# First hand-synchronised Bass version of the fused layer: layernorm, blocked gated delta-rule attention and top-2 expert FFN, with semaphores across five engines

A Trainium2 kernel in raw Bass, reviewed for correctness before it was run.

## The reference

~~~python
import numpy as np
import jax
import jax.numpy as jnp
def _softmax(x, axis=-1):
    return jax.nn.softmax(x, axis=axis)
def _gelu(x):
    return jax.nn.gelu(x, approximate=True)
def _silu(x):
    return jax.nn.silu(x)
def _sigmoid(x):
    return jax.nn.sigmoid(x)
def _layernorm(x, axis=-1, eps=1e-05):
    m = jnp.mean(x, axis=axis, keepdims=True)
    v = jnp.var(x, axis=axis, keepdims=True)
    return (x - m) / jnp.sqrt(v + eps)
def _scatter_add(tgt, idx, src, axis=0):
    return tgt.at[idx].add(src)
def _segment_sum(src, seg, n):
    return jax.ops.segment_sum(src, seg, n)
kernel_name = 'mk_prb_d1_jaxref_r8_66dc09'
def setup_inputs(seed: int=0):
    np.random.seed(seed)
    _w = jnp.asarray
    def _L0_attn_setup():
        import jax, jax.numpy as jnp
        import numpy as np
        LN_EPS = 1e-05
        def _rmsnorm(x, w):
            eps = jnp.finfo(x.dtype).eps
            return x * jax.lax.rsqrt(jnp.mean(x * x, axis=-1, keepdims=True) + eps) * w
        def _layernorm(x, w, b):
            mu = jnp.mean(x, axis=-1, keepdims=True)
            var = jnp.mean((x - mu) ** 2, axis=-1, keepdims=True)
            return (x - mu) * jax.lax.rsqrt(var + LN_EPS) * w + b
        def _gated_delta_rule_scan(q, k, v, lam_h, beta_h):
            B, L, H, d = q.shape
            qT = jnp.moveaxis(q, 1, 0)
            kT = jnp.moveaxis(k, 1, 0)
            vT = jnp.moveaxis(v, 1, 0)
            lam = lam_h[None, :, None, None]
            beta = beta_h[None, :, None, None]
            def step(S, inp):
                q_t, k_t, v_t = inp
                S = S * lam
                err = v_t - jnp.einsum('bhk,bhkv->bhv', k_t, S)
                S = S + beta * (k_t[..., :, None] * err[..., None, :])
                o_t = jnp.einsum('bhk,bhkv->bhv', q_t, S)
                return (S, o_t)
            S0 = jnp.zeros((B, H, d, d), dtype=q.dtype)
            _, o = jax.lax.scan(step, S0, (qT, kT, vT))
            return jnp.moveaxis(o, 0, 1)
        def _apan_forward(x, W, k_norm_w, o_norm_w, o_norm_b, eta_raw, lam_logit):
            B, L, D = x.shape
            H = eta_raw.shape[0]
            d = D // H
            lam = jax.nn.sigmoid(lam_logit)
            eta = jnp.tanh(eta_raw)
            x_act = x
            static_out = x_act @ W.T
            k = _rmsnorm(x_act.reshape(B, L, H, d), k_norm_w)
            q = k
            v_neg = -static_out.reshape(B, L, H, d)
            beta_neg = -(eta * (1.0 - lam) / d)
            o_dyn = _gated_delta_rule_scan(q, k, v_neg, lam, beta_neg)
            return _layernorm(static_out + o_dyn.reshape(B, L, D), o_norm_w, o_norm_b)
        key = jax.random.key(seed)
        k0, k1 = jax.random.split(key)
        B, L, D, H = (4, 256, 128, 16)
        x = jax.random.normal(k0, (B, L, D), dtype=jnp.float32)
        W = jax.random.normal(k1, (D, D), dtype=jnp.float32) / np.sqrt(D)
        k_norm_w = jnp.ones((D // H,), dtype=jnp.float32)
        o_norm_w = jnp.ones((D,), dtype=jnp.float32)
        o_norm_b = jnp.zeros((D,), dtype=jnp.float32)
        eta_raw = jnp.full((H,), float(np.arctanh(0.5)), dtype=jnp.float32)
        lam_logit = jnp.full((H,), float(np.log(0.99 / 0.01)), dtype=jnp.float32)
        return {'x': x, 'W': W, 'k_norm_w': k_norm_w, 'o_norm_w': o_norm_w, 'o_norm_b': o_norm_b, 'eta_raw': eta_raw, 'lam_logit': lam_logit}
    _L0_attn_in = _L0_attn_setup()
    def _L0_ffn_setup():
        import jax, jax.numpy as jnp
        import numpy as np
        TOP_K = 2
        def _mlp(x, w_fc, w_proj):
            return jnp.square(jax.nn.relu(x @ w_fc.T)) @ w_proj.T
        key = jax.random.key(seed)
        ks = jax.random.split(key, 6)
        B, S, D, E = (4, 256, 128, 8)
        d_ff = 4 * D
        x = jax.random.normal(ks[0], (B, S, D), dtype=jnp.float32)
        router_w = jax.random.normal(ks[1], (E, D), dtype=jnp.float32) * 0.02
        w_fc = jax.random.normal(ks[2], (E, d_ff, D), dtype=jnp.float32) * 0.02
        w_proj = jax.random.normal(ks[3], (E, D, d_ff), dtype=jnp.float32) * 0.02
        shared_fc = jax.random.normal(ks[4], (d_ff, D), dtype=jnp.float32) * 0.02
        shared_proj = jax.random.normal(ks[5], (D, d_ff), dtype=jnp.float32) * 0.02
        return {'x': x, 'router_w': router_w, 'w_fc': w_fc, 'w_proj': w_proj, 'shared_fc': shared_fc, 'shared_proj': shared_proj}
    _L0_ffn_in = _L0_ffn_setup()
    _d = {'L0_attn_x': _L0_attn_in['x'], 'L0_attn_W': _L0_attn_in['W'], 'L0_attn_k_norm_w': _L0_attn_in['k_norm_w'], 'L0_attn_o_norm_w': _L0_attn_in['o_norm_w'], 'L0_attn_o_norm_b': _L0_attn_in['o_norm_b'], 'L0_attn_eta_raw': _L0_attn_in['eta_raw'], 'L0_attn_lam_logit': _L0_attn_in['lam_logit'], 'L0_ffn_router_w': _L0_ffn_in['router_w'], 'L0_ffn_w_fc': _L0_ffn_in['w_fc'], 'L0_ffn_w_proj': _L0_ffn_in['w_proj'], 'L0_ffn_shared_fc': _L0_ffn_in['shared_fc'], 'L0_ffn_shared_proj': _L0_ffn_in['shared_proj']}
    _x0 = _d['L0_attn_x']
    _d['L0_attn_x'] = jax.random.normal(jax.random.fold_in(jax.random.key(seed), 1), (4, 1024, 128), dtype=_x0.dtype)
    del _x0
    return _d
def reference(L0_attn_x, L0_attn_W, L0_attn_k_norm_w, L0_attn_o_norm_w, L0_attn_o_norm_b, L0_attn_eta_raw, L0_attn_lam_logit, L0_ffn_router_w, L0_ffn_w_fc, L0_ffn_w_proj, L0_ffn_shared_fc, L0_ffn_shared_proj):
    def _L0_attn_ref(x, W, k_norm_w, o_norm_w, o_norm_b, eta_raw, lam_logit):
        import jax, jax.numpy as jnp
        import numpy as np
        LN_EPS = 1e-05
        def _rmsnorm(x, w):
            eps = jnp.finfo(x.dtype).eps
            return x * jax.lax.rsqrt(jnp.mean(x * x, axis=-1, keepdims=True) + eps) * w
        def _layernorm(x, w, b):
            mu = jnp.mean(x, axis=-1, keepdims=True)
            var = jnp.mean((x - mu) ** 2, axis=-1, keepdims=True)
            return (x - mu) * jax.lax.rsqrt(var + LN_EPS) * w + b
        def _gated_delta_rule_scan(q, k, v, lam_h, beta_h):
            B, L, H, d = q.shape
            qT = jnp.moveaxis(q, 1, 0)
            kT = jnp.moveaxis(k, 1, 0)
            vT = jnp.moveaxis(v, 1, 0)
            lam = lam_h[None, :, None, None]
            beta = beta_h[None, :, None, None]
            def step(S, inp):
                q_t, k_t, v_t = inp
                S = S * lam
                err = v_t - jnp.einsum('bhk,bhkv->bhv', k_t, S)
                S = S + beta * (k_t[..., :, None] * err[..., None, :])
                o_t = jnp.einsum('bhk,bhkv->bhv', q_t, S)
                return (S, o_t)
            S0 = jnp.zeros((B, H, d, d), dtype=q.dtype)
            _, o = jax.lax.scan(step, S0, (qT, kT, vT))
            return jnp.moveaxis(o, 0, 1)
        def _apan_forward(x, W, k_norm_w, o_norm_w, o_norm_b, eta_raw, lam_logit):
            B, L, D = x.shape
            H = eta_raw.shape[0]
            d = D // H
            lam = jax.nn.sigmoid(lam_logit)
            eta = jnp.tanh(eta_raw)
            x_act = x
            static_out = x_act @ W.T
            k = _rmsnorm(x_act.reshape(B, L, H, d), k_norm_w)
            q = k
            v_neg = -static_out.reshape(B, L, H, d)
            beta_neg = -(eta * (1.0 - lam) / d)
            o_dyn = _gated_delta_rule_scan(q, k, v_neg, lam, beta_neg)
            return _layernorm(static_out + o_dyn.reshape(B, L, D), o_norm_w, o_norm_b)
        return _apan_forward(x, W, k_norm_w, o_norm_w, o_norm_b, eta_raw, lam_logit)
    def _L0_ffn_ref(x, router_w, w_fc, w_proj, shared_fc, shared_proj):
        import jax, jax.numpy as jnp
        import numpy as np
        TOP_K = 2
        def _mlp(x, w_fc, w_proj):
            return jnp.square(jax.nn.relu(x @ w_fc.T)) @ w_proj.T
        B, S, D = x.shape
        E = router_w.shape[0]
        T = B * S
        flat = x.reshape(T, D)
        logits = flat @ router_w.T
        probs = jax.nn.softmax(logits.astype(jnp.float32), axis=-1)
        topk_p, topk_i = jax.lax.top_k(probs, TOP_K)
        topk_w = (topk_p / jnp.maximum(topk_p.sum(-1, keepdims=True), 1e-09)).astype(flat.dtype)
        combine = jnp.zeros((T, E), dtype=flat.dtype)
        combine = combine.at[jnp.arange(T)[:, None], topk_i].add(topk_w)
        out = jnp.zeros_like(flat)
        for e in range(E):
            out = out + _mlp(flat, w_fc[e], w_proj[e]) * combine[:, e:e + 1]
        out = out + _mlp(flat, shared_fc, shared_proj)
        return out.reshape(B, S, D)
    x = L0_attn_x
    xn = _layernorm(x, axis=-1)
    x = x + _L0_attn_ref(xn, L0_attn_W, L0_attn_k_norm_w, L0_attn_o_norm_w, L0_attn_o_norm_b, L0_attn_eta_raw, L0_attn_lam_logit) + _L0_ffn_ref(xn, L0_ffn_router_w, L0_ffn_w_fc, L0_ffn_w_proj, L0_ffn_shared_fc, L0_ffn_shared_proj)
    return x
_drawn_inputs = setup_inputs
def setup_inputs(seed=0):
    import zlib
    import numpy as np
    out = dict(_drawn_inputs(seed))
    spreads = {'L0_attn_k_norm_w': (1.0, 0.6),
     'L0_attn_o_norm_w': (1.0, 0.2),
     'L0_attn_o_norm_b': (0.0, 0.1),
     'L0_attn_eta_raw': (0.5493061542510986, 0.6),
     'L0_attn_lam_logit': (4.595119953155518, 0.6)}
    factors = {'L0_ffn_router_w': 4.625,
     'L0_ffn_w_fc': 4.43,
     'L0_ffn_w_proj': 4.065,
     'L0_ffn_shared_fc': 3.125,
     'L0_ffn_shared_proj': 2.856}
    for name, (base, spread) in spreads.items():
        noise = np.random.default_rng([zlib.crc32(name.encode()), seed]).standard_normal(out[name].shape)
        drawn = base * np.exp(spread * noise) if base else spread * noise
        out[name] = jnp.asarray(drawn.astype(out[name].dtype))
    for name, factor in factors.items():
        out[name] = (out[name] * factor).astype(out[name].dtype)
    return out
~~~

## The kernel

A first version; none has passed the check yet.

The kernel keeps the whole layer on chip. It normalises the input, transposes the activations and keys, and turns the delta-rule scan into blocks of 16 steps that are solved by forward substitution on per-head Gram products. A loop over 32 token tiles then carries a block-diagonal state `R` per batch, while eight routed experts and the shared expert run on TensorE and ScalarE between the state updates. Each kind of event has its own semaphore, and `xn`, `tmp` and the PSUM tensors are reused once their first contents are dead.

~~~python
import numpy as np
import concourse.bass as bass
import concourse.mybir as mybir
F32 = mybir.dt.float32
ALU = mybir.AluOpType
ACT = mybir.ActivationFunctionType
AX = mybir.AxisListType
P = 128
B, L, D, H = 4, 1024, 128, 16
HD = D // H
E, FF = 8, 512
SH = E
FC = FF // P
TB = 16
TS = 2 * TB
NT = L // TS
NB = L // TB
LN_EPS = 1e-5
RMS_EPS = float(np.finfo(np.float32).eps)
class Count:
    def __init__(self, sem):
        self.sem, self.n = sem, 0
    def up(self, ins):
        ins.then_inc(self.sem, 1)
        self.n += 1
        return self.n
def build(nc, x, wT, knw, onw, onb, eta, lam, rwT, fcT, pjT, out):
    from contextlib import ExitStack
    with ExitStack() as ctx:
        def sb(name, shape, dt=F32):
            return ctx.enter_context(nc.sbuf_tensor(name, shape, dt))
        def sem(name):
            return ctx.enter_context(nc.semaphore(name))
        xs = sb("xs", [P, NT, D])
        xn = sb("xn", [P, NT, D])
        kn = sb("kn", [P, NT, D])
        tmp = sb("tmp", [P, NT * D])
        xnT = sb("xnT", [P, NT, P])
        KT = sb("KT", [P, TB, B * NB])
        GY = sb("GY", [P, TB, 2, B * NB])
        U = [tmp[:, NT * D // 2 + 2 * D * i:NT * D // 2 + 2 * D * (i + 1)].rearrange("p (r d) -> p r d", r=2) for i in range(2)]
        w_sb = sb("w_sb", [P, D])
        rw_sb = sb("rw_sb", [P, E])
        knw_sb = sb("knw_sb", [P, HD])
        onw_sb = sb("onw_sb", [P, D])
        onb_sb = sb("onb_sb", [P, D])
        eta_sb = sb("eta_sb", [P, 1])
        lam_sb = sb("lam_sb", [P, 1])
        fc_sb = [sb(f"fc{e}", [P, FF]) for e in range(E + 1)]
        pj_sb = [sb(f"pj{e}", [P, FC, D]) for e in range(E + 1)]
        ident = sb("ident", [P, P])
        same = sb("same", [P, P])
        headsum = sb("headsum", [P, TB, P])
        decay = sb("decay", [P, P])
        powr = sb("powr", [P, TB + 1])
        cpow = sb("cpow", [P, TB + 1])
        small = sb("small", [P, 8])
        keyw = sb("keyw", [P, 2 * B + 1, D])
        keywT = sb("keywT", [P, 2, P])
        half = sb("half", [P, 2])
        st = sb("st", [P, 4, NT])
        ks = sb("ks", [P, 2, NT * H])
        fac = sb("fac", [P, NT, H])
        pr = sb("pr", [P, NT, E])
        pa = sb("pa", [P, NT, E])
        pb = sb("pb", [P, NT, E])
        rank = sb("rank", [P, E])
        comb = sb("comb", [P, NT, E])
        KP = [sb(f"KP{i}", [P, TB - 1, NB]) for i in range(2)]
        R = sb("R", [P, B, D])
        YS = [sb(f"YS{i}", [P, P]) for i in range(2)]
        GS = [sb(f"GS{i}", [P, P]) for i in range(2)]
        KM = [xn[:, 8 * i:8 * i + 8, :] for i in range(2)]
        G0 = [sb(f"G0{i}", [P, D]) for i in range(2)]
        hr = [xn[:, 16 + 4 * i:20 + 4 * i, :].rearrange("p i d -> p (i d)") for i in range(2)]
        hs = [xn[:, 24 + 4 * i:28 + 4 * i, :].rearrange("p i d -> p (i d)") for i in range(2)]
        yb = sb("yb", [P, D])
        yst = sb("yst", [P, 6])
        ymv = sb("ymv", [P, 4])
        ysd = sb("ysd", [P, 1])
        acc = sb("acc", [P, 2, D])
        yo = [sb(f"yo{i}", [P, D]) for i in range(2)]
        ps = [ctx.enter_context(nc.psum_tensor(f"ps{i}", [P, 1024], F32)) for i in range(4)]
        pst = [ps[0][:, 0:512], ps[0][:, 512:1024], ps[1][:, 0:512], ps[1][:, 512:1024]]
        pslog = ps[2][:, 0:NT * E]
        pskw = ps[3][:, 0:2 * P]
        psH = [ps[0][:, 0:512], ps[0][:, 512:1024]]
        psY = [ps[1][:, 0:D], ps[1][:, D:2 * D]]
        psG = ps[1][:, 512:512 + D]
        psU = ps[2][:, 0:D]
        psR = ps[3][:, 0:512]
        x_in, w_in, const_in = sem("x_in"), sem("w_in"), sem("const_in")
        fc_in, pj_in = sem("fc_in"), sem("pj_in")
        masks_made = sem("masks_made")
        lam_act, const_made, keywT_made, keyw_moved = sem("lam_act"), sem("const_made"), sem("keywT_made"), sem("keyw_moved")
        cent_made, sq_made, var_made, sd_made = sem("cent_made"), sem("sq_made"), sem("var_made"), sem("sd_made")
        xn_made, kn_made, kn_sq = sem("xn_made"), sem("kn_made"), sem("kn_sq")
        xnT_ps, xnT_made = sem("xnT_ps"), sem("xnT_made")
        kT_ps, kT_made = sem("kT_ps"), sem("kT_made")
        stat_ps, stat_made, y0_made = sem("stat_ps"), sem("stat_made"), sem("y0_made")
        logits_ps, max_made, exp_made, comb_made = sem("logits_ps"), sem("max_made"), sem("exp_made"), sem("comb_made")
        kp_made, gram_ps, gram_used, gy_made = sem("kp_made"), sem("gram_ps"), sem("gram_used"), sem("gy_made")
        staged, g0_ps, g0_made = sem("staged"), sem("g0_ps"), sem("g0_made")
        u_ps, u_made, r_ps, r_made = sem("u_ps"), sem("u_made"), sem("r_ps"), sem("r_made")
        h_ps, h_relu, h_made, y_ps, y_used = sem("h_ps"), sem("h_relu"), sem("h_made"), sem("y_ps"), sem("y_used")
        yvar_made, ysd_made, yo_made, out_done = sem("yvar_made"), sem("ysd_made"), sem("yo_made"), sem("out_done")
        dve_c, act_c, pool_c = sem("dve_c"), sem("act_c"), sem("pool_c")
        def tile_cols(t3):
            return t3.rearrange("p t (b i r) -> p b i r t", b=B, r=2)
        KTv = tile_cols(KT[:, :, :])
        Gv = tile_cols(GY[:, :, 0, :])
        Yv = tile_cols(GY[:, :, 1, :])
        def head_col(ap):
            return ap.rearrange("(h o) -> h o", o=1).to_broadcast([H, HD])
        block = ctx.enter_context(nc.Block())
        @block.sync
        def _(sp):
            sp.dma_start(lam_sb[:, :], head_col(lam)).then_inc(const_in, 16)
            sp.dma_start(eta_sb[:, :], head_col(eta)).then_inc(const_in, 16)
            for b in range(B):
                sp.dma_start(xs[b * TS:(b + 1) * TS, :, :],
                             x[b].rearrange("(i q) d -> q i d", q=TS)).then_inc(x_in, 16)
            sp.dma_start(knw_sb[:, :], knw.rearrange("(o k) -> o k", o=1).to_broadcast([P, HD])).then_inc(const_in, 16)
            sp.dma_start(onw_sb[:, :], onw.rearrange("(o k) -> o k", o=1).to_broadcast([P, D])).then_inc(const_in, 16)
            sp.dma_start(onb_sb[:, :], onb.rearrange("(o k) -> o k", o=1).to_broadcast([P, D])).then_inc(const_in, 16)
            sp.dma_start(w_sb[:, :], wT).then_inc(w_in, 16)
            sp.dma_start(rw_sb[:, :], rwT).then_inc(w_in, 16)
            for e in [SH] + list(range(E)):
                sp.dma_start(fc_sb[e][:, :], fcT[:, e, :]).then_inc(fc_in, 16)
                sp.dma_start(pj_sb[e][:, :, :], pjT[:, e, :, :]).then_inc(pj_in, 16)
            with sp.Fori(0, NT // 2) as it:
                for u in range(2):
                    sp.wait_ge(yo_made, it * 2 + (u + 1))
                    for b in range(B):
                        sp.dma_start(out[b].rearrange("(i q) d -> i q d", q=TS)[bass.ds(it * 2 + u, 1)].rearrange("o q d -> (o q) d"),
                                     yo[u][b * TS:(b + 1) * TS, :]).then_inc(out_done, 16)
            sp.wait_ge(out_done, NT * B * 16)
        @block.gpsimd
        def _(pool):
            m = Count(masks_made)
            m.up(nc.gpsimd.memset(ident[:, :], 0.0))
            m.up(nc.gpsimd.memset(same[:, :], 1.0))
            m.up(nc.gpsimd.iota(rank[:, :], pattern=[[-1, E]], base=E, channel_multiplier=0,
                                allow_small_or_imprecise_dtypes=True))
            pool.wait_ge(masks_made, m.n)
            m.up(nc.gpsimd.affine_select(out=ident[:, :], in_=ident[:, :], compare_op=ALU.not_equal, fill=1.0,
                                         base=0, pattern=[[-1, P]], channel_multiplier=1))
            sv = same[:, :].rearrange("p (h k) -> p h k", k=HD)
            m.up(nc.gpsimd.affine_select(out=sv, in_=sv, compare_op=ALU.is_ge, fill=0.0,
                                         base=0, pattern=[[-HD, H], [0, HD]], channel_multiplier=1))
            pool.wait_ge(masks_made, m.n)
            m.up(nc.gpsimd.affine_select(out=sv, in_=sv, compare_op=ALU.is_ge, fill=0.0,
                                         base=HD - 1, pattern=[[HD, H], [0, HD]], channel_multiplier=-1))
            m.up(nc.gpsimd.memset(R[:, :, :], 0.0))
            m.up(nc.gpsimd.memset(keyw[:, 0:2 * B, :], 0.0))
            assert m.n == MASKS
            pool.wait_ge(kT_made, NT)
            with pool.Fori(0, B) as b:
                cols = bass.ds(b * NB, NB)
                for s in range(TB - 1):
                    n = TB - 1 - s
                    if s >= 2:
                        pool.wait_ge(gram_ps, b * (TB - 1) + (s - 1))
                    else:
                        pool.wait_ge(gram_used, b * (TB - 1))
                    nc.gpsimd.tensor_tensor(KP[s % 2][:, 0:n, :], KT[:, s + 1:TB, cols],
                                            KT[:, s:s + 1, cols].to_broadcast([P, n, NB]), ALU.mult).then_inc(kp_made, 1)
            pool.wait_ge(gy_made, B * (TB - 1))
            pool.wait_ge(keyw_moved, 3)
            with pool.Fori(0, NT // 2) as it:
                for u in range(2):
                    i = it * 2 + u
                    if u == 0:
                        pool.wait_ge(r_made, it * 4)
                    else:
                        pool.wait_ge(r_made, it * 4)
                    for dst, src in ((GS[u], Gv), (YS[u], Yv)):
                        for b in range(B):
                            nc.gpsimd.tensor_copy(dst[:, b * TS:(b + 1) * TS].rearrange("p (r t) -> p r t", r=2),
                                                  src[:, b, bass.ds(i, 1)].rearrange("p o r t -> p (o r) t")).then_inc(staged, 1)
                    nc.gpsimd.tensor_tensor(KM[u], kn[:, bass.ds(i, 1), :].to_broadcast([P, 2 * B, D]),
                                            keyw[:, 0:2 * B, :], ALU.mult).then_inc(staged, 1)
        @block.scalar
        def _(act):
            act.wait_ge(const_in, 32)
            nc.scalar.activation(small[:, 0:1], lam_sb[:, :], ACT.Exp, scale=-1.0).then_inc(lam_act, 1)
            nc.scalar.activation(small[:, 1:2], eta_sb[:, :], ACT.Tanh).then_inc(lam_act, 1)
            act.wait_ge(cent_made, 1)
            nc.scalar.activation(tmp[:, :], xn[:, :, :].rearrange("p i d -> p (i d)"), ACT.Square).then_inc(sq_made, 1)
            act.wait_ge(var_made, 1)
            nc.scalar.activation(st[:, 2, :], st[:, 1, :], ACT.Sqrt).then_inc(sd_made, 1)
            act.wait_ge(xn_made, 1)
            nc.scalar.activation(tmp[:, :], xn[:, :, :].rearrange("p i d -> p (i d)"), ACT.Square).then_inc(sq_made, 1)
            for g in range(NT // 4):
                act.wait_ge(xnT_ps, g + 1)
                nc.scalar.copy(xnT[:, 4 * g:4 * g + 4, :].rearrange("p i t -> p (i t)"), pst[g % 2]).then_inc(xnT_made, 1)
            act.wait_ge(var_made, 2)
            nc.scalar.activation(ks[:, 1, :], ks[:, 0, :], ACT.Sqrt).then_inc(sd_made, 1)
            act.wait_ge(kn_made, 1)
            nc.scalar.activation(tmp[:, :], kn[:, :, :].rearrange("p i d -> p (i d)"), ACT.Square).then_inc(sq_made, 1)
            for i in range(NT):
                if i % 4 == 0:
                    act.wait_ge(kT_ps, i // 4 + 1)
                nc.scalar.copy(KTv[:, :, i], pst[2 + i // 4 % 2][:, P * (i % 4):P * (i % 4 + 1)]
                               .rearrange("p (b r t) -> p b r t", b=B, r=2)).then_inc(kT_made, 1)
            for i in range(NT):
                if i % 4 == 0:
                    act.wait_ge(stat_ps, i // 4 + 1)
                nc.scalar.copy(Gv[:, :, i], pst[i // 4 % 2][:, P * (i % 4):P * (i % 4 + 1)]
                               .rearrange("p (b r t) -> p b r t", b=B, r=2)).then_inc(stat_made, 1)
            act.wait_ge(const_made, CONSTS)
            act.wait_ge(kT_made, NT)
            for t in range(TB):
                nc.scalar.activation(GY[:, t, 1, :], KT[:, t, :], ACT.Copy, scale=powr[:, t + 1:t + 2]).then_inc(y0_made, 1)
            act.wait_ge(max_made, 1)
            nc.scalar.activation(pa[:, :, :], pr[:, :, :], ACT.Exp).then_inc(exp_made, 1)
            with act.Fori(0, NT // 2) as it:
                for u in range(2):
                    for n in range(E + 1):
                        k = u * (E + 1) + n
                        unit = it * (2 * (E + 1)) + k
                        act.wait_ge(h_ps, unit + 1)
                        nc.scalar.activation(hr[k % 2][:, :], psH[k % 2], ACT.Relu).then_inc(h_relu, 1)
                        if k >= 2:
                            act.wait_ge(y_ps, unit - 1)
                        else:
                            act.wait_ge(y_used, it * (2 * (E + 1)))
                        act.wait_ge(h_relu, unit + 1)
                        nc.scalar.activation(hs[k % 2][:, :], hr[k % 2][:, :], ACT.Square).then_inc(h_made, 1)
                        if n == 0:
                            act.wait_ge(g0_ps, it * 2 + (u + 1))
                            nc.scalar.copy(G0[u][:, :], psG).then_inc(g0_made, 1)
                        if n == E:
                            act.wait_ge(yvar_made, it * 2 + (u + 1))
                            nc.scalar.activation(ysd[:, :], ymv[:, 2:3], ACT.Sqrt).then_inc(ysd_made, 1)
        @block.vector
        def _(dve):
            c = Count(dve_c)
            def link(ins):
                dve.wait_ge(dve_c, c.up(ins))
            v = nc.vector
            q = Count(const_made)
            def qlink(ins):
                dve.wait_ge(const_made, q.up(ins))
            dve.wait_ge(masks_made, MASKS)
            dve.wait_ge(lam_act, 2)
            qlink(v.tensor_scalar(small[:, 2:3], small[:, 0:1], 1.0, None, ALU.add))
            q.up(v.memset(powr[:, 0:1], 1.0))
            qlink(v.reciprocal(powr[:, 1:2], small[:, 2:3]))
            qlink(v.tensor_scalar(small[:, 3:4], powr[:, 1:2], -1.0, 1.0, ALU.mult, ALU.add))
            qlink(v.tensor_scalar(small[:, 4:5], small[:, 3:4], small[:, 1:2], 1.0 / HD, ALU.mult, ALU.mult))
            for n in range(2, TB + 1):
                qlink(v.tensor_scalar(powr[:, n:n + 1], powr[:, n - 1:n], powr[:, 1:2], None, ALU.mult))
            qlink(v.tensor_scalar(cpow[:, :], powr[:, :], small[:, 4:5], None, ALU.mult))
            q.up(v.tensor_scalar(decay[:, :], ident[:, :], powr[:, TB:TB + 1], None, ALU.mult))
            q.up(v.tensor_tensor(headsum[:, :, :], same[:, :].unsqueeze(1).to_broadcast([P, TB, P]),
                                 cpow[:, 0:TB].unsqueeze(2).to_broadcast([P, TB, P]), ALU.mult))
            for t in range(TB):
                q.up(v.tensor_copy(keywT[:, 0, :].rearrange("p (a t) -> p a t", t=TB)[:, :, t:t + 1],
                                   cpow[:, TB - 1 - t:TB - t].unsqueeze(1).to_broadcast([P, P // TB, 1])))
            q.up(v.tensor_copy(keywT[:, 1, :], small[:, 4:5].to_broadcast([P, P])))
            assert q.n == CONSTS
            dve.wait_ge(x_in, 64)
            link(v.tensor_reduce(st[:, 0, :], xs[:, :, :], AX.X, ALU.add))
            link(v.tensor_scalar(st[:, 3, :], st[:, 0, :], 1.0 / D, None, ALU.mult))
            v.tensor_tensor(xn[:, :, :], xs[:, :, :], st[:, 3, :].unsqueeze(2).to_broadcast([P, NT, D]),
                            ALU.subtract).then_inc(cent_made, 1)
            dve.wait_ge(sq_made, 1)
            link(v.tensor_reduce(st[:, 0, :], tmp[:, :].rearrange("p (i d) -> p i d", d=D), AX.X, ALU.add))
            v.tensor_scalar(st[:, 1, :], st[:, 0, :], 1.0 / D, LN_EPS, ALU.mult, ALU.add).then_inc(var_made, 1)
            dve.wait_ge(sd_made, 1)
            link(v.reciprocal(st[:, 3, :], st[:, 2, :]))
            dve.wait_ge(cent_made, 1)
            v.tensor_tensor(xn[:, :, :], xn[:, :, :], st[:, 3, :].unsqueeze(2).to_broadcast([P, NT, D]),
                            ALU.mult).then_inc(xn_made, 1)
            dve.wait_ge(sq_made, 2)
            link(v.tensor_reduce(ks[:, 1, :], tmp[:, :].rearrange("p (i k) -> p i k", k=HD), AX.X, ALU.add))
            v.tensor_scalar(ks[:, 0, :], ks[:, 1, :], 1.0 / HD, RMS_EPS, ALU.mult, ALU.add).then_inc(var_made, 1)
            dve.wait_ge(sd_made, 2)
            link(v.reciprocal(ks[:, 0, :], ks[:, 1, :]))
            dve.wait_ge(xn_made, 1)
            knv = kn[:, :, :].rearrange("p i (h k) -> p (i h) k", k=HD)
            link(v.tensor_tensor(knv, xn[:, :, :].rearrange("p i (h k) -> p (i h) k", k=HD),
                                 ks[:, 0, :].unsqueeze(2).to_broadcast([P, NT * H, HD]), ALU.mult))
            dve.wait_ge(const_in, 5 * 16)
            v.tensor_tensor(knv, knv, knw_sb[:, :].unsqueeze(1).to_broadcast([P, NT * H, HD]),
                            ALU.mult).then_inc(kn_made, 1)
            dve.wait_ge(keywT_made, 1)
            k3 = Count(keyw_moved)
            k3.up(v.tensor_copy(keyw[:, 2 * B, :], pskw[:, P:2 * P]))
            k3.up(v.tensor_reduce(half[:, 0:1], ident[:, :].rearrange("p (b r t) -> p b r t", b=B, r=2)[:, :, 0, :],
                                  AX.XY, ALU.add))
            dve.wait_ge(keyw_moved, 2)
            link(v.tensor_scalar(half[:, 1:2], half[:, 0:1], -1.0, 1.0, ALU.mult, ALU.add))
            for b in range(B):
                rows = slice(b * TS, (b + 1) * TS)
                for r in range(2):
                    ins = v.tensor_scalar(keyw[rows, r * B + b, :], pskw[rows, 0:P], half[rows, r:r + 1], None, ALU.mult)
                    if b < B - 1 or r == 0:
                        c.up(ins)
            k3.up(ins)
            dve.wait_ge(sq_made, 3)
            link(v.tensor_reduce(ks[:, 0, :], tmp[:, :].rearrange("p (i k) -> p i k", k=HD), AX.X, ALU.add))
            link(v.tensor_tensor(fac[:, :, :], ks[:, 0, :].rearrange("p (i h) -> p i h", h=H),
                                 keyw[:, 2 * B, :].rearrange("p (h k) -> p k h", k=HD)[:, 0:1, :]
                                 .to_broadcast([P, NT, H]), ALU.mult))
            link(v.tensor_scalar(fac[:, :, :], fac[:, :, :], 1.0, None, ALU.add))
            def over_e(ap):
                return ap.unsqueeze(2).to_broadcast([P, NT, E])
            dve.wait_ge(logits_ps, 1)
            lg = pslog.rearrange("p (i e) -> p i e", e=E)
            link(v.tensor_reduce(st[:, 0, :], lg, AX.X, ALU.max))
            v.tensor_tensor(pr[:, :, :], lg, over_e(st[:, 0, :]), ALU.subtract).then_inc(max_made, 1)
            dve.wait_ge(exp_made, 1)
            link(v.tensor_reduce(st[:, 0, :], pa[:, :, :], AX.X, ALU.add))
            link(v.reciprocal(st[:, 1, :], st[:, 0, :]))
            link(v.tensor_tensor(pr[:, :, :], pa[:, :, :], over_e(st[:, 1, :]), ALU.mult))
            rankb = rank[:, :].unsqueeze(1).to_broadcast([P, NT, E])
            for k in range(2):
                link(v.tensor_reduce(st[:, k, :], pr[:, :, :], AX.X, ALU.max))
                link(v.tensor_tensor(pb[:, :, :], pr[:, :, :], over_e(st[:, k, :]), ALU.is_equal))
                link(v.tensor_tensor(pb[:, :, :], pb[:, :, :], rankb, ALU.mult))
                link(v.tensor_reduce(st[:, 2, :], pb[:, :, :], AX.X, ALU.max))
                link(v.tensor_tensor(pa[:, :, :], pb[:, :, :], over_e(st[:, 2, :]), ALU.is_equal))
                dst = comb if k == 0 else pb
                link(v.tensor_tensor(dst[:, :, :], pa[:, :, :], over_e(st[:, k, :]), ALU.mult))
                if k == 0:
                    link(v.tensor_tensor(pr[:, :, :], pr[:, :, :], comb[:, :, :], ALU.subtract))
                    link(v.tensor_tensor(pr[:, :, :], pr[:, :, :], pa[:, :, :], ALU.subtract))
            link(v.tensor_tensor(comb[:, :, :], comb[:, :, :], pb[:, :, :], ALU.add))
            link(v.tensor_tensor(st[:, 2, :], st[:, 0, :], st[:, 1, :], ALU.add))
            link(v.tensor_scalar(st[:, 2, :], st[:, 2, :], 1e-9, None, ALU.max))
            link(v.reciprocal(st[:, 3, :], st[:, 2, :]))
            link(v.tensor_tensor(comb[:, :, :], comb[:, :, :], over_e(st[:, 3, :]), ALU.mult))
            dve.wait_ge(stat_made, NT)
            dve.wait_ge(y0_made, TB)
            prod = tmp[:, 0:(TB - 1) * 2 * NB].rearrange("p (t g c) -> p t g c", g=2, c=NB)
            with dve.Fori(0, B) as b:
                cols = bass.ds(b * NB, NB)
                for s in range(TB - 1):
                    n = TB - 1 - s
                    step = b * (TB - 1) + s
                    dve.wait_ge(gram_ps, step + 1)
                    if s > 0:
                        dve.wait_ge(gy_made, step)
                    gram = ps[s % 2][:, 0:n * NB].rearrange("p (t o c) -> p t o c", o=1, c=NB)
                    v.tensor_tensor(prod[:, 0:n], gram.to_broadcast([P, n, 2, NB]),
                                    GY[:, s:s + 1, :, cols].to_broadcast([P, n, 2, NB]), ALU.mult).then_inc(gram_used, 1)
                    dve.wait_ge(gram_used, step + 1)
                    v.tensor_tensor(GY[:, s + 1:TB, :, cols], GY[:, s + 1:TB, :, cols], prod[:, 0:n],
                                    ALU.add).then_inc(gy_made, 1)
            base = c.n
            with dve.Fori(0, NT // 2) as it:
                c.n = 0
                def llink(ins):
                    dve.wait_ge(dve_c, it * LINKS + (base + c.up(ins)))
                for u in range(2):
                    i = it * 2 + u
                    def collect(lo, hi):
                        for n in range(lo, hi):
                            k = u * (E + 1) + n
                            unit = it * (2 * (E + 1)) + k
                            dve.wait_ge(y_ps, unit + 1)
                            if n == 0:
                                v.tensor_tensor(acc[:, 0, :], psY[k % 2], xs[:, bass.ds(i, 1), :].rearrange("p o d -> p (o d)"),
                                                ALU.add).then_inc(y_used, 1)
                            else:
                                dve.wait_ge(y_used, unit)
                                v.scalar_tensor_tensor(acc[:, n % 2, :], psY[k % 2],
                                                       comb[:, bass.ds(i, 1), n - 1:n].rearrange("p o e -> p (o e)"),
                                                       acc[:, 1 - n % 2, :], ALU.mult, ALU.add).then_inc(y_used, 1)
                    for r in range(2):
                        blk = it * 4 + (u * 2 + r)
                        dve.wait_ge(u_ps, blk + 1)
                        if r == 0:
                            dve.wait_ge(g0_made, it * 2 + (u + 1))
                        v.tensor_tensor(U[u][:, r, :], psU, G0[u][:, :],
                                        ALU.add).then_inc(u_made, 1)
                        collect((0, 4)[r], (2, 6)[r])
                        dve.wait_ge(r_ps, blk + 1)
                        v.tensor_tensor(R[:, :, :], psR.rearrange("p (b d) -> p b d", b=B),
                                        same[:, :].unsqueeze(1).to_broadcast([P, B, D]), ALU.mult).then_inc(r_made, 1)
                        collect((2, 6)[r], (4, 8)[r])
                    dve.wait_ge(u_made, it * 4 + (u * 2 + 2))
                    llink(v.tensor_scalar(yb[:, :], U[u][:, 0, :], half[:, 0:1], None, ALU.mult))
                    llink(v.scalar_tensor_tensor(yb[:, :], U[u][:, 1, :], half[:, 1:2], yb[:, :],
                                                 ALU.mult, ALU.add))
                    ybv = yb[:, :].rearrange("p (h k) -> p h k", k=HD)
                    llink(v.tensor_tensor(ybv, ybv, fac[:, bass.ds(i, 1), :].rearrange("p o h -> p (o h)").unsqueeze(2)
                                          .to_broadcast([P, H, HD]), ALU.mult))
                    llink(v.bn_stats(yst[:, :], yb[:, :]))
                    llink(v.bn_aggr(ymv[:, 0:2], yst[:, :]))
                    v.tensor_scalar(ymv[:, 2:3], ymv[:, 1:2], LN_EPS, None, ALU.add).then_inc(yvar_made, 1)
                    collect(8, 9)
                    dve.wait_ge(ysd_made, it * 2 + (u + 1))
                    llink(v.reciprocal(ymv[:, 3:4], ysd[:, :]))
                    llink(v.tensor_scalar(yb[:, :], yb[:, :], ymv[:, 0:1], ymv[:, 3:4], ALU.subtract, ALU.mult))
                    llink(v.tensor_tensor(yb[:, :], yb[:, :], onw_sb[:, :], ALU.mult))
                    llink(v.tensor_tensor(yb[:, :], yb[:, :], onb_sb[:, :], ALU.add))
                    dve.wait_ge(y_used, it * (2 * (E + 1)) + (u + 1) * (E + 1))
                    dve.wait_ge(out_done, it * (2 * B * 16))
                    v.tensor_tensor(yo[u][:, :], yb[:, :], acc[:, E % 2, :], ALU.add).then_inc(yo_made, 1)
                assert c.n == LINKS, c.n
        @block.tensor
        def _(pe):
            mm, tr = nc.tensor.matmul, nc.tensor.transpose
            pe.wait_ge(masks_made, MASKS)
            pe.wait_ge(xn_made, 1)
            for g in range(NT // 4):
                if g >= 2:
                    pe.wait_ge(xnT_made, g - 1)
                for j in range(4):
                    ins = tr(pst[g % 2][:, P * j:P * j + P], xn[:, 4 * g + j, :], ident[:, :])
                ins.then_inc(xnT_ps, 1)
            pe.wait_ge(w_in, 32)
            pe.wait_ge(xnT_made, NT // 4)
            for i in range(NT):
                ins = mm(pslog[:, E * i:E * i + E], xnT[:, i, :], rw_sb[:, :], start=True, stop=True)
            ins.then_inc(logits_ps, 1)
            pe.wait_ge(const_made, CONSTS)
            tr(pskw[:, 0:P], keywT[:, 0, :], ident[:, :])
            tr(pskw[:, P:2 * P], keywT[:, 1, :], ident[:, :]).then_inc(keywT_made, 1)
            pe.wait_ge(kn_made, 1)
            for g in range(NT // 4):
                if g >= 2:
                    pe.wait_ge(kT_made, 4 * (g - 1))
                for j in range(4):
                    ins = tr(pst[2 + g % 2][:, P * j:P * j + P], kn[:, 4 * g + j, :], ident[:, :])
                ins.then_inc(kT_ps, 1)
            for g in range(NT // 4):
                if g >= 2:
                    pe.wait_ge(stat_made, 4 * (g - 1))
                mm(pst[g % 2], w_sb[:, :], xnT[:, 4 * g:4 * g + 4, :].rearrange("p i t -> p (i t)"),
                   start=True, stop=True).then_inc(stat_ps, 1)
            pe.wait_ge(stat_made, NT)
            with pe.Fori(0, B) as b:
                for s in range(TB - 1):
                    n = TB - 1 - s
                    step = b * (TB - 1) + s
                    pe.wait_ge(kp_made, step + 1)
                    if s >= 2:
                        pe.wait_ge(gram_used, step - 1)
                    else:
                        pe.wait_ge(gram_used, b * (TB - 1))
                    for t in range(n):
                        ins = mm(ps[s % 2][:, t * NB:(t + 1) * NB], headsum[:, t + 1, :], KP[s % 2][:, t, :],
                                 start=True, stop=True)
                    ins.then_inc(gram_ps, 1)
            pe.wait_ge(gram_used, B * (TB - 1))
            pe.wait_ge(fc_in, 16 * (E + 1))
            pe.wait_ge(pj_in, 16 * (E + 1))
            UNITS = 2 * (E + 1)
            with pe.Fori(0, NT // 2) as it:
                for u in range(2):
                    i = it * 2 + u
                    def up(n):
                        k = u * (E + 1) + n
                        e = SH if n == 0 else n - 1
                        if k >= 2:
                            pe.wait_ge(h_relu, it * UNITS + (k - 1))
                        else:
                            pe.wait_ge(h_relu, it * UNITS)
                        for f in range(FC):
                            ins = mm(psH[k % 2][:, f * P:f * P + P], fc_sb[e][:, f * P:f * P + P],
                                     xnT[:, bass.ds(i, 1), :].rearrange("p o t -> p (o t)"), start=True, stop=True)
                        ins.then_inc(h_ps, 1)
                    def down(n):
                        k = u * (E + 1) + n
                        e = SH if n == 0 else n - 1
                        pe.wait_ge(h_made, it * UNITS + (k + 1))
                        if k >= 2:
                            pe.wait_ge(y_used, it * UNITS + (k - 1))
                        else:
                            pe.wait_ge(y_used, it * UNITS)
                        for f in range(FC):
                            ins = mm(psY[k % 2], hs[k % 2][:, f * P:f * P + P], pj_sb[e][:, f, :],
                                     start=(f == 0), stop=(f == FC - 1))
                        ins.then_inc(y_ps, 1)
                    def units(lo, hi):
                        for n in range(lo, hi):
                            down(n)
                            if n + 2 <= E:
                                up(n + 2)
                    pe.wait_ge(staged, it * 18 + (9 * u + 9))
                    if u == 0:
                        pe.wait_ge(g0_made, it * 2)
                    else:
                        pe.wait_ge(g0_made, it * 2 + 1)
                    tr(psG, GS[u][:, :], ident[:, :]).then_inc(g0_ps, 1)
                    up(0)
                    up(1)
                    for r in range(2):
                        blk = it * 4 + (u * 2 + r)
                        pe.wait_ge(r_made, blk)
                        for b in range(B):
                            ins = mm(psU[b * TS:(b + 1) * TS, :], YS[u][:, b * TS:(b + 1) * TS], R[:, b, :], start=True, stop=True)
                        ins.then_inc(u_ps, 1)
                        units((0, 4)[r], (2, 6)[r])
                        mm(psR, decay[:, :], R[:, :, :].rearrange("p b d -> p (b d)"), start=True, stop=False)
                        pe.wait_ge(u_made, blk + 1)
                        for b in range(B):
                            ins = mm(psR[:, b * D:(b + 1) * D], KM[u][:, r * B + b, :],
                                     U[u][:, r, :], start=False, stop=(b == B - 1))
                        ins.then_inc(r_ps, 1)
                        units((2, 6)[r], (4, 9)[r])
MASKS = 8
CONSTS = 1 + 1 + 3 + (TB - 1) + 1 + 2 + TB + 1
LINKS = 2 * 9
def kernel(L0_attn_x, L0_attn_W, L0_attn_k_norm_w, L0_attn_o_norm_w, L0_attn_o_norm_b, L0_attn_eta_raw,
           L0_attn_lam_logit, L0_ffn_router_w, L0_ffn_w_fc, L0_ffn_w_proj, L0_ffn_shared_fc, L0_ffn_shared_proj):
    import concourse.bacc as bacc
    from concourse.bass_utils import run_bass_kernel_spmd
    def lay(a, order=None):
        a = np.asarray(a)
        return np.ascontiguousarray(a.transpose(order) if order else a)
    fc = np.concatenate([np.asarray(L0_ffn_w_fc), np.asarray(L0_ffn_shared_fc)[None]])
    pj = np.concatenate([np.asarray(L0_ffn_w_proj), np.asarray(L0_ffn_shared_proj)[None]])
    ins = {
        "x": lay(L0_attn_x),
        "wT": lay(L0_attn_W, (1, 0)),
        "knw": lay(L0_attn_k_norm_w), "onw": lay(L0_attn_o_norm_w), "onb": lay(L0_attn_o_norm_b),
        "eta": lay(L0_attn_eta_raw), "lam": lay(L0_attn_lam_logit),
        "rwT": lay(L0_ffn_router_w, (1, 0)),
        "fcT": lay(fc, (2, 0, 1)),
        "pjT": lay(pj.reshape(E + 1, D, FC, P), (3, 0, 2, 1)),
    }
    nc = bacc.Bacc("TRN2", target_bir_lowering=False, num_devices=1)
    aps = [nc.dram_tensor(n, a.shape, mybir.dt.from_np(a.dtype), kind="ExternalInput").ap() for n, a in ins.items()]
    out = nc.dram_tensor("out", (B, L, D), F32, kind="ExternalOutput").ap()
    build(nc, *aps, out)
    r = run_bass_kernel_spmd(nc, [ins], core_ids=[0])
    return r.results[0]["out"]
~~~

## The check

The check is the build for the chip, then a run in the instruction-level simulator with its race detector on. The run must end, and the outputs must be finite and agree with the reference within bounds. The ways it can end:

A. it passes
B. a data race: two accesses to the same memory (SBUF, PSUM or DRAM) that nothing orders, a PSUM bank conflict among them
C. a semaphore race: a wait that different increments can meet, or an increment or clear that is not ordered with a wait and can change what the wait sees
D. deadlock or hang: instructions wait on each other for ever, whether the build finds the cycle, the simulator stops, or the run times out
E. NaN or inf turns up in an output or on the way
F. wrong values: finite, but they differ from the reference by more than the check allows
G. a read of memory that was never written or still holds another tile's data, or an access out of bounds
H. the build refuses the kernel: no space, an operand or instruction that the hardware rules do not allow, or a check of the builder such as low-precision accumulation
I. the chip stops the program with an error

## The review, before the run

**Algebra (safe).** With `v = -static` and `q = k`, the output is `u_t(1 + c|k_t|²)`, which is `fac`. `headsum[:, t + 1, :]` carries cλ^(t+1), `powr[t+1]` scales the keys, and `keyw` carries cλ^(15−t) masked by batch and half. The top-2 code breaks ties by `rank` and drives the first winner to −1. The weight layouts agree with the matmuls.

**Space (tight but fits).** The SBUF tensors sum to about 211,270 bytes per partition, against about 212,800 usable. PSUM is exactly 16 KiB. `prod` ends at column 1920 of `tmp` and `U` starts at 2048. `KM`, `hr` and `hs` split `xn` without overlap. They are written only after `gy_made` or `h_ps`, when the readers of `xn` are done.

**Counts (safe).** `CONSTS` = 40 and `MASKS` = 8 match the code. Each tile has 9 links, so `LINKS` = 18. Each tile stages 9 items, so `it * 18 + (9 * u + 9)` is right. Gram steps number 60 on all three engines.

**Deadlock (none found).** ScalarE blocks on `yvar_made` only after its ninth `h_made`. VectorE reaches `yvar_made` before `collect(8, 9)`. The `y_used`, `h_relu` and `r_made` waits all point to earlier work.

**Output reuse (safe).** At u=0, `out_done >= it * 128` can be met only by every store of the earlier trips. At u=1 it is already met.

**PSUM accumulation (safe).** The `decay` matmul sets the bits of all 512 columns of `psR`, and the four updates add to them. The `psY` groups never interleave.

**Doubtful 1: `const_in`.** SP issues the `lam` and `eta` loads, then the four `x` loads, then `knw`, `onw` and `onb`, with no wait between them. All five constant loads add 16 to `const_in`, for a total of 80.

ScalarE begins with `act.wait_ge(const_in, 32)` and reads `lam_sb` and `eta_sb`. Any mix of completions summing to 32 meets that wait, for example `knw` and `onw`, while `lam` is still in flight. The Trainium skill's DMA page says completion is not FIFO per issuing engine, and that a partial count on a shared semaphore does not show which transfer landed.

The other input loads are awaited at their full totals: `x_in` 64, `w_in` 32, and `fc_in` and `pj_in` 144 each. This is ScalarE's first wait, so a detector that treats loads as unordered stops here. It deserves the least trust.

**Doubtful 2: `psY`.** `psY = [ps[1][:, 0:D], ps[1][:, D:2*D]]` puts both buffers in one 2 KiB bank. `down` for unit k waits only for `y_used` of unit k−2, so TensorE may write one half while VectorE reads unit k−1 from the other.

In `units(6, 9)`, `down(7)` and `down(8)` run back to back, so an overlap is likely. The skill's PSUM page makes this a collision even at disjoint columns. It is a real fault, but it is reached much later. The other double buffers (`psH`, `pst`, the gram tensors) alternate banks.

**Doubtful 3: same-engine reuse.** At s=0 of a new batch, `prod` is overwritten with no wait on the previous add. At n=0, `acc[:, 0, :]` is overwritten with no wait on the `yo` add. Both are write-after-read on in-order VectorE and probably tolerated.

**Build risks.** The `lam` load pairs a [128,1] destination with a [16,8] source. `psU` has an output at partition 96. `comb` is a per-partition scalar at a register offset.

**Uninitialised reads and numerics (safe).** `R`, `keyw`, `GY` and `powr` are fully written before use. The unused rows of `U` are finite before the mask. All arithmetic is fp32.

Chances: A 11%, B 32%, C 40%, D 2%, E 1%, F 3%, G 1%, H 9%, I 1%.

Forecast: C

## The result

The version failed with a semaphore race.

~~~text
SemaphoreRace: Activation (I-459) waits for semaphore $102 const_in >= 32, which can be met by SP (I-52) (incremented it to 16), SP (I-53) (incremented it to 32) and also by SP (I-53) (incremented it to 32), SP (I-58) (incremented it to 48): on hardware the wait may pass after either.
~~~

## The repair

A later version passed the same check. Against the failing version:

~~~diff
--- before.py
+++ after.py
@@ -85,11 +85,11 @@
         pslog = ps[2][:, 0:NT * E]
         pskw = ps[3][:, 0:2 * P]
         psH = [ps[0][:, 0:512], ps[0][:, 512:1024]]
-        psY = [ps[1][:, 0:D], ps[1][:, D:2 * D]]
-        psG = ps[1][:, 512:512 + D]
+        psY = [ps[1][:, 0:D], ps[1][:, 512:512 + D]]
+        psG = ps[2][:, 512:512 + D]
         psU = ps[2][:, 0:D]
         psR = ps[3][:, 0:512]
-        x_in, w_in, const_in = sem("x_in"), sem("w_in"), sem("const_in")
+        x_in, w_in, const_in, head_in = sem("x_in"), sem("w_in"), sem("const_in"), sem("head_in")
         fc_in, pj_in = sem("fc_in"), sem("pj_in")
         masks_made = sem("masks_made")
         lam_act, const_made, keywT_made, keyw_moved = sem("lam_act"), sem("const_made"), sem("keywT_made"), sem("keyw_moved")
@@ -103,7 +103,8 @@
         staged, g0_ps, g0_made = sem("staged"), sem("g0_ps"), sem("g0_made")
         u_ps, u_made, r_ps, r_made = sem("u_ps"), sem("u_made"), sem("r_ps"), sem("r_made")
         h_ps, h_relu, h_made, y_ps, y_used = sem("h_ps"), sem("h_relu"), sem("h_made"), sem("y_ps"), sem("y_used")
-        yvar_made, ysd_made, yo_made, out_done = sem("yvar_made"), sem("ysd_made"), sem("yo_made"), sem("out_done")
+        yvar_made, ysd_made, yo_made = sem("yvar_made"), sem("ysd_made"), sem("yo_made")
+        out_done = [sem(f"out_done{i}") for i in range(2)]
         dve_c, act_c, pool_c = sem("dve_c"), sem("act_c"), sem("pool_c")
         def tile_cols(t3):
             return t3.rearrange("p t (b i r) -> p b i r t", b=B, r=2)
@@ -115,8 +116,8 @@
         block = ctx.enter_context(nc.Block())
         @block.sync
         def _(sp):
-            sp.dma_start(lam_sb[:, :], head_col(lam)).then_inc(const_in, 16)
-            sp.dma_start(eta_sb[:, :], head_col(eta)).then_inc(const_in, 16)
+            sp.dma_start(lam_sb[:, :], head_col(lam)).then_inc(head_in, 16)
+            sp.dma_start(eta_sb[:, :], head_col(eta)).then_inc(head_in, 16)
             for b in range(B):
                 sp.dma_start(xs[b * TS:(b + 1) * TS, :, :],
                              x[b].rearrange("(i q) d -> q i d", q=TS)).then_inc(x_in, 16)
@@ -133,8 +134,9 @@
                     sp.wait_ge(yo_made, it * 2 + (u + 1))
                     for b in range(B):
                         sp.dma_start(out[b].rearrange("(i q) d -> i q d", q=TS)[bass.ds(it * 2 + u, 1)].rearrange("o q d -> (o q) d"),
-                                     yo[u][b * TS:(b + 1) * TS, :]).then_inc(out_done, 16)
-            sp.wait_ge(out_done, NT * B * 16)
+                                     yo[u][b * TS:(b + 1) * TS, :]).then_inc(out_done[u], 16)
+            for u in range(2):
+                sp.wait_ge(out_done[u], NT // 2 * B * 16)
         @block.gpsimd
         def _(pool):
             m = Count(masks_made)
@@ -182,7 +184,7 @@
                                             keyw[:, 0:2 * B, :], ALU.mult).then_inc(staged, 1)
         @block.scalar
         def _(act):
-            act.wait_ge(const_in, 32)
+            act.wait_ge(head_in, 32)
             nc.scalar.activation(small[:, 0:1], lam_sb[:, :], ACT.Exp, scale=-1.0).then_inc(lam_act, 1)
             nc.scalar.activation(small[:, 1:2], eta_sb[:, :], ACT.Tanh).then_inc(lam_act, 1)
             act.wait_ge(cent_made, 1)
@@ -282,7 +284,7 @@
             knv = kn[:, :, :].rearrange("p i (h k) -> p (i h) k", k=HD)
             link(v.tensor_tensor(knv, xn[:, :, :].rearrange("p i (h k) -> p (i h) k", k=HD),
                                  ks[:, 0, :].unsqueeze(2).to_broadcast([P, NT * H, HD]), ALU.mult))
-            dve.wait_ge(const_in, 5 * 16)
+            dve.wait_ge(const_in, 3 * 16)
             v.tensor_tensor(knv, knv, knw_sb[:, :].unsqueeze(1).to_broadcast([P, NT * H, HD]),
                             ALU.mult).then_inc(kn_made, 1)
             dve.wait_ge(keywT_made, 1)
@@ -341,8 +343,7 @@
                     n = TB - 1 - s
                     step = b * (TB - 1) + s
                     dve.wait_ge(gram_ps, step + 1)
-                    if s > 0:
-                        dve.wait_ge(gy_made, step)
+                    dve.wait_ge(gy_made, step)
                     gram = ps[s % 2][:, 0:n * NB].rearrange("p (t o c) -> p t o c", o=1, c=NB)
                     v.tensor_tensor(prod[:, 0:n], gram.to_broadcast([P, n, 2, NB]),
                                     GY[:, s:s + 1, :, cols].to_broadcast([P, n, 2, NB]), ALU.mult).then_inc(gram_used, 1)
@@ -362,6 +363,7 @@
                             unit = it * (2 * (E + 1)) + k
                             dve.wait_ge(y_ps, unit + 1)
                             if n == 0:
+                                dve.wait_ge(yo_made, i)
                                 v.tensor_tensor(acc[:, 0, :], psY[k % 2], xs[:, bass.ds(i, 1), :].rearrange("p o d -> p (o d)"),
                                                 ALU.add).then_inc(y_used, 1)
                             else:
@@ -380,7 +382,7 @@
                         dve.wait_ge(r_ps, blk + 1)
                         v.tensor_tensor(R[:, :, :], psR.rearrange("p (b d) -> p b d", b=B),
                                         same[:, :].unsqueeze(1).to_broadcast([P, B, D]), ALU.mult).then_inc(r_made, 1)
-                        collect((2, 6)[r], (4, 8)[r])
+                        collect((2, 6)[r], (4, 7)[r])
                     dve.wait_ge(u_made, it * 4 + (u * 2 + 2))
                     llink(v.tensor_scalar(yb[:, :], U[u][:, 0, :], half[:, 0:1], None, ALU.mult))
                     llink(v.scalar_tensor_tensor(yb[:, :], U[u][:, 1, :], half[:, 1:2], yb[:, :],
@@ -389,6 +391,7 @@
                     llink(v.tensor_tensor(ybv, ybv, fac[:, bass.ds(i, 1), :].rearrange("p o h -> p (o h)").unsqueeze(2)
                                           .to_broadcast([P, H, HD]), ALU.mult))
                     llink(v.bn_stats(yst[:, :], yb[:, :]))
+                    collect(7, 8)
                     llink(v.bn_aggr(ymv[:, 0:2], yst[:, :]))
                     v.tensor_scalar(ymv[:, 2:3], ymv[:, 1:2], LN_EPS, None, ALU.add).then_inc(yvar_made, 1)
                     collect(8, 9)
@@ -398,7 +401,7 @@
                     llink(v.tensor_tensor(yb[:, :], yb[:, :], onw_sb[:, :], ALU.mult))
                     llink(v.tensor_tensor(yb[:, :], yb[:, :], onb_sb[:, :], ALU.add))
                     dve.wait_ge(y_used, it * (2 * (E + 1)) + (u + 1) * (E + 1))
-                    dve.wait_ge(out_done, it * (2 * B * 16))
+                    dve.wait_ge(out_done[u], it * (B * 16))
                     v.tensor_tensor(yo[u][:, :], yb[:, :], acc[:, E % 2, :], ALU.add).then_inc(yo_made, 1)
                 assert c.n == LINKS, c.n
         @block.tensor
~~~

## Which parts matter

Each of these was run through the same check:

- only the part of the repair at lines 88 to 92 (from `psY = [ps[1][:, 0:D], ps[1][:, D:2 * D]]`) of the failing version: failed with a semaphore race, as before
- only the part of the repair at lines 285 to 345 (from `dve.wait_ge(const_in, 5 * 16)`) of the failing version: failed with a semaphore race, as before
- only the part of the repair at lines 365 to 383 (from `v.tensor_tensor(acc[:, 0, :], psY[k % 2], xs[:, bass.ds(i, 1), :].rear`) of the failing version: failed with a semaphore race, as before
- the repair without its part at lines 285 to 345 (from `dve.wait_ge(const_in, 5 * 16)`) of the failing version: deadlocked ("DeadlockException: Deadlock detected! / simulate(): machine quiescent with 64 timeline(s) still parked — deadlock: /   core 0 I-1528: parked on DeviceAcquire { device: Engine { engine: PE, component: WAIT_STAGE }, role: OTHER, parts: DeviceParts { mask: 65535, mode: 0 } }")
- the repair without its part at lines 365 to 383 (from `v.tensor_tensor(acc[:, 0, :], psY[k % 2], xs[:, bass.ds(i, 1), :].rear`) of the failing version: failed with a data race ("RaceCondition: Single-core race (core 0) / WRITE(acc) without proper synchronization with prior op READ(acc) which is DVE instruction #235, but this WRITE is only synchronized with DVE instructions through #234. / Prior Instruction I-1286 : DVE TensorTensor wait:S[out_done0]>=R[DVE_tmp_1283] out=[dt.float32@yo0_set:[[128, 128], [1, 128]]] in=[dt.float32@yb_set:[[128, 128], [1, 128]], dt.float32@acc_set:[[256, 128], [1, 128]]] op=AluOpType.add  update:S[yo_made]++1")

## Why

Five loads on SP add 16 each to one semaphore. In code order they are `lam`, `eta`, then, after the four `x` loads that count on `x_in`, `knw`, `onw` and `onb`. SP waits on nothing between them, so all five can be in flight together. The total is 80.

ScalarE starts with `act.wait_ge(const_in, 32)` and then reads `lam_sb` and `eta_sb`. The author's reading needs the 32 to come from the first two loads. Any two finished loads give the same sum.

The tool names two ways to meet the wait. Counting DMAs from I-52 in code order gives `lam` as I-52, `eta` as I-53, the four `x` loads as I-54 to I-57, and `knw` as I-58. The first way is I-52 and I-53, which is `lam` plus `eta`. The second is I-53 and I-58, which is `eta` plus `knw` with `lam` still missing. Both sum to 32, hence the message. The "to 48" on I-58 is the running total in program order.

**What removes it.** The repair declares `head_in`, moves the `lam` and `eta` loads onto it, and changes the wait to `act.wait_ge(head_in, 32)`. Only two increments of 16 ever reach `head_in`, so 32 is its full total and no other mix can meet it. This is a cure, because `lam_sb` and `eta_sb` have landed when the wait passes.

`const_in` keeps three loads, so `dve.wait_ge(const_in, 3 * 16)` must follow. This line alone does not help: the part at lines 285 to 345 on its own failed as before. Without that part the repair deadlocks. In code order, SP issues its three `const_in` loads, which reach 48, and VectorE then stands at `dve.wait_ge(const_in, 5 * 16)`. No instruction is left that could raise the count to 80. The `kn` multiply behind that wait never runs, so `kn_made`, for which TensorE waits, never rises. The printed part of the message names a parked TensorE instruction and not this wait; the arithmetic supplies it. That part also holds the `gy_made` change, but the Gram loop comes after the blocked wait.

**Not enough alone.** The part at lines 88 to 92 moves `psY` and `psG` between banks, which does not bear on the message, and declares `head_in`, which the cure needs. Alone it failed as before. The part at lines 365 to 383 alone also failed as before.

The latter part matters for a second fault. Without it, the check reports a write of `acc` that is not ordered after the `yo` add's read of `acc`. `dve.wait_ge(yo_made, i)` before the n=0 write supplies that order. This run is not a clean isolation: it also restores `collect((2, 6)[r], (4, 8)[r])` while the added `collect(7, 8)` stays, so unit 7 is collected twice. The message still names the `acc` pair.

**Not settled.** No run isolates the `psY` bank move, the split of `out_done`, the unconditional `gy_made` wait or the shift of unit 7. Whether the check would object without each of them is not run. A version with only `head_in` and the two changed waits is not run either; the `acc` result suggests that it would fail next on a data race.

## On a chip

It could do harm on a chip: the Trainium skill's DMA page says that completion is not FIFO per issuing engine and that an intermediate count does not tell which bytes have landed. ScalarE could then read stale `lam_sb` or `eta_sb`, and the error would spread through `small`, `powr` and `cpow` to the whole attention part. No chip run is shown, and how often `lam`, issued first, would really be late is not known.

## The review in hindsight

The review chose the right letter. The deciding step was to compare each input wait with the full total of its semaphore. `x_in` 64, `w_in` 32, and `fc_in` and `pj_in` 144 were all totals, while `act.wait_ge(const_in, 32)` asked for 32 of 80. It also placed this as ScalarE's first wait, and so ahead of the `psY` question. Its example mix was `knw` with `onw`; the tool named `eta` with `knw`, which is the same fault.

One step was wrong. Under "Doubtful 3" it said of the reuse of `prod` and `acc`: "Both are write-after-read on in-order VectorE and probably tolerated." That assumed program order on one engine counts as order for the detector. The code gave a hint against it, since it waits on VectorE's own semaphores almost everywhere, for example `dve.wait_ge(gram_used, step + 1)` between two VectorE instructions, though that wait orders a read after a write. The run without the part at lines 365 to 383 reports exactly the `acc` pair as a data race. The `prod` case received a wait in the repair, but no run isolates it.

Its statement that the shared `psY` bank "is a real fault" is neither confirmed nor refuted: the repair separates the banks, and no run tests that alone.

## What to carry to other kernels

For each semaphore that several DMAs raise, add up every increment that can have been issued before the wait passes, landed or in flight, and compare the sum with each wait: where nothing orders those DMAs among themselves, a wait below that total does not say which transfer landed. Give an early subset its own semaphore, and lower the remaining waits in the same change, or they wait for a count that never comes. When a buffer is written again on the same engine, look for a wait that covers the last read of it, because for `acc` on VectorE this check did not accept program order.
